# A change to a kernel

A Trainium2 kernel in raw Bass. Each change is traced through the code before it is run; then its result is given, and at the end why.

## The inputs

From the reference program:

~~~python
kernel_name = 'mk_decoder_postln_d1_seqx_r4_85ff9e'
~~~

The reference program's inputs, by name, type and shape:

~~~text
x: float32 [32, 128, 256]
ctx_1024: float32 [32, 128, 256]
L0_attn_W_in: float32 [1024, 256]
L0_attn_W_conv: float32 [512, 1, 4]
L0_attn_b_conv: float32 [512]
L0_attn_W_x: float32 [32, 512]
L0_attn_W_dt: float32 [512, 512]
L0_attn_b_dt: float32 [512]
L0_attn_W_out: float32 [256, 512]
L0_attn_A_log: float32 [512, 16]
L0_attn_D: float32 [512]
L0_xattn_w_q: float32 [256, 256]
L0_xattn_b_q: float32 [256]
L0_xattn_w_k: float32 [256, 256]
L0_xattn_b_k: float32 [256]
L0_xattn_w_v: float32 [256, 256]
L0_xattn_b_v: float32 [256]
L0_xattn_w_o: float32 [256, 256]
L0_xattn_b_o: float32 [256]
L0_ffn_w1: float32 [1024, 256]
L0_ffn_b1: float32 [1024]
L0_ffn_w2: float32 [256, 1024]
L0_ffn_b2: float32 [256]
~~~

## The kernel

This version passes the check below. Parts that the changes do not touch are left out, as marked.

~~~python
import concourse.bass as bass
from concourse import mybir
from contextlib import ExitStack
def decoder_layer(nc, xT_d, x_d, ctxT_d, w_inT_d, w_conv_d, b_conv_d, w_xT_d, w_dtT_d, b_dt_d, w_outT_d,
                  A_log_d, D_d, wq_d, bq_d, wk_d, bk_d, wv_d, bv_d, wo_d, bo_d, w1_d, b1_d, w2_d, b2_d,
                    out_d, x2_d, b_rows_d, wints_d):
    fp32, bf16 = mybir.dt.float32, mybir.dt.bfloat16
    ALU, ACT, AX = mybir.AluOpType, mybir.ActivationFunctionType, mybir.AxisListType
    SEQS, L, DM = x_d.shape
    P = 128
    KM = DM // P
    DI = w_dtT_d.shape[0]
    C = DI // P
    NS = A_log_d.shape[1]
    TAPS = w_conv_d.shape[1]
    B = 4
    TOK = B * L
    TILES = SEQS // B
    H, DH = 16, DM // 16
    HG = 4
    NG = H // HG
    HP = P // DH
    VW = DH + 1
    CT = 32
    FF = w1_d.shape[0]
# ... lines 26 to 32 stand in the diff
    BIG = 2.0 ** 60
    MAGIC = 1.5 * 2.0 ** 23
    MASKED = -4.0e9
    ctx = ExitStack()
    with ctx:
        def sb(name, shape, dt=fp32):
            return ctx.enter_context(nc.sbuf_tensor(name, shape, dt))
        def sem(name):
            return ctx.enter_context(nc.semaphore(name))
# ... lines 42 to 44 left out
        w_out = sb("w_out", [P, C, DM])
        w_att = sb("w_att", [P, 4, KM, DM])
# ... lines 47 to 53 left out
        bv = sb("bv", [P, DM])
        bo = sb("bo", [P, DM])
        b1 = sb("b1", [P, FC])
        identf = sb("identf", [P, P])
# ... lines 58 to 66 left out
        xres = sb("xres", [P, B, DM])
# ... lines 68 to 70 left out
        xg = sb("xg", [P, 2, C, 2, TOK])
# ... lines 72 to 76 left out
        x2all = Bb[:, :, :].rearrange("p n t -> p (n t)").rearrange("p (s d) -> p s d", d=DM)
# ... lines 78 to 82 left out
        r1 = xres
# ... lines 84 to 87 left out
        x1 = sb("x1", [P, DM])
        x1b = sb("x1b", [P, 2, DM])
        x1T = sb("x1T", [P, KM, L])
        qT = x1T
# ... lines 92 to 146 left out
        bank = [ctx.enter_context(nc.psum_tensor(f"bank{i}", [P, 512], fp32)) for i in range(8)]
        pb, ob = bank[0], bank[1]
# ... lines 149 to 151 left out
        sbank = [bank[5], bank[6]]
        ab = bank[7]
# ... lines 154 to 160 left out
        b_stored = sem("b_stored")
        b_spread = [sem(f"b_spread{g}") for g in range(NS // BG)]
        kb_in = [sem("kb_in0"), sem("kb_in1")]
        x2_stored = [sem("x2_stored0"), sem("x2_stored1")]
        x2_back = sem("x2_back")
        out_stored = [sem("out_stored0"), sem("out_stored1")]
        consts = sem("consts")
        blocks_zero = sem("blocks_zero")
        consts_v = sem("consts_v")
# ... lines 170 to 175 left out
        kv_full = sem("kv_full")
# ... lines 177 to 201 left out
        r1_done = sem("r1_done")
# ... lines 203 to 211 left out
        q_copied = sem("q_copied")
        s_full = sem("s_full")
        max_done = sem("max_done")
        exp_done = sem("exp_done")
        pt_full = sem("pt_full")
        pt_copied = sem("pt_copied")
        ot_full = sem("ot_full")
        ot_copied = sem("ot_copied")
# ... lines 220 to 225 left out
        r2_done = sem("r2_done")
# ... lines 227 to 259 left out
        class Tile:
            def __init__(self, r, k):
                self.r, self.k = r, k
                self.t = 2 * r + k
                self.half = r + k // 2
                self.slot = k % 2
            def next(self):
                return Tile(self.r, self.k + 1)
            def prev(self):
                return Tile(self.r, self.k - 1)
        def counted(eng, count):
            eng.reg_add(count, count, 1)
# ... lines 272 to 282 stand in the diff
                    first_product(g, f)
            def sequences(g):
                for b in range(B):
                    second_product(g, b)
            chunks(FIRST)
            with eng.Fori(0, (TILES - 2) // 2) as r:
                for k in range(2):
                    chunks(Tile(r, k + 1))
                    sequences(Tile(r, k))
            chunks(LAST)
            sequences(LAST.prev())
# ... lines 294 to 307 stand in the diff
            for chunk, at in enumerate(DT_AT):
# ... lines 309 to 316 stand in the diff
            c, n = divmod(p + LEAD, NS)
            if c < C:
                return t, c, n
            return (t.next(), 0, n) if has_next else None
# ... lines 321 to 326 left out
        WEIGHTS += [(w_att[:, i, :, :], rows(w)) for i, w in enumerate((wq_d, wk_d, wv_d, wo_d))]
# ... lines 328 to 332 left out
        def _(sp):
            def load_xT(f):
                sp.dma_start(xT[:, f.slot, :, :], rows(xT_d)[:, :, bass.ds(f.t * TOK, TOK)]).then_inc(xT_in[f.slot], 16)
            def load_ctx(f):
                sp.dma_start(ctxT[:, :, :], rows(ctxT_d)[:, :, bass.ds(f.t * TOK, TOK)]).then_inc(ctx_in, 16)
            def load_xres(f):
                sp.dma_start(xres[:, :, :], x_d.rearrange("s l d -> l s d")[:, bass.ds(f.t * B, B), :])\
                    .then_inc(xres_in, 16)
            def store_b(f):
# ... lines 342 to 361 stand in the diff
                        sp.dma_start(KB[DH * h:DH * h + DH, b % 2, m, h, :],
                                     kT[DH * h:DH * h + DH, m, b * L:b * L + L]).then_inc(kb_in[b % 2], 16)
            def store_x2(a, b):
# ... lines 365 to 399 stand in the diff
                sp.dma_start(dst, src).then_inc(weights, 16)
            load_ctx(FIRST)
            load_xres(FIRST)
            sp.wait_ge(wq_copied, 8)
            sp.dma_start(wints_d, wq_flat).then_inc(wq_stored, 16)
# ... lines 405 to 435 stand in the diff
                    sp.wait_ge(x3_done, B * g.t + B)
                    sp.dma_start(out_d.rearrange("s l d -> l s d")[:, bass.ds(B * g.t, B), :], x3[k])\
                        .then_inc(out_stored[k], 16)
            for s in range(2):
                sp.wait_ge(out_stored[s], 16 * TILES // 2)
        @block.gpsimd
        def _(pool):
            nc.gpsimd.memset(identf[:, :], 0.0).then_inc(consts, 1)
            nc.gpsimd.memset(mask[:, :, :], 0.0).then_inc(consts, 1)
            pool.wait_ge(consts, 2)
            nc.gpsimd.affine_select(out=identf[:, :], in_=identf[:, :], compare_op=ALU.not_equal, fill=1.0,
                                    base=0, pattern=[[-1, P]], channel_multiplier=1).then_inc(consts, 1)
            nc.gpsimd.affine_select(out=mask[:, :, :], in_=mask[:, :, :], compare_op=ALU.is_ge, fill=MASKED,
                                    base=0, pattern=[[0, HG], [-1, L]], channel_multiplier=1).then_inc(consts, 1)
            pool.wait_ge(consts, 4)
            nc.gpsimd.tensor_copy(identb[:, :], identf[:, :]).then_inc(consts, 1)
            def silu(f, chunk, has_prev):
# ... lines 453 to 455 left out
                nc.gpsimd.tensor_tensor(xg[:, f.slot, chunk, :, :], zz[:, :, :], sg[:, :, :], ALU.mult)\
                    .then_inc(xg_done, 1)
            def dt_x(t, c):
                pool.wait_ge(dt_done, C * t.t + c + 1)
                nc.gpsimd.tensor_tensor(v[:, c % 2, :], dt[:, c % 2, :], xg[:, t.slot, c, 0, :], ALU.mult)\
                    .then_inc(v_done, 1)
            def drive(t, c, n, first=False):
# ... lines 463 to 467 left out
                if not (first and c == 0 and n < 4):
                    pool.wait_ge(scan_done, s - 3)
                nc.gpsimd.tensor_tensor(u[:, n % 4, :], v[:, c % 2, :], Bb[:, n, :], ALU.mult).then_inc(u_done, 1)
# ... lines 471 to 485 stand in the diff
                                silu(t.next(), chunk, has_prev)
                    at = dt_piece(p)
                    if at and at[1] == 5 and (has_next or not at[2]):
                        dt_x(t.next() if at[2] else t, at[0])
            pool.wait_ge(wq_copied, 8)
            pool.wait_ge(wq_stored, 16)
            nc.gpsimd.memset(KB[:, :, :, :, :], 0.0).then_inc(blocks_zero, 1)
            for c in range(C):
                silu(FIRST, c, False)
            dt_x(FIRST, 0)
# ... lines 496 to 503 stand in the diff
            nc.gpsimd.partition_all_reduce(g2, hmax, P, bass.bass_isa.ReduceOp.max).then_inc(g2_done, 1)
            pool.wait_ge(b2q_done, 1)
            pool.wait_ge(x2_back, 16 * TILES)
            with pool.Fori(0, TILES) as g:
                pool.wait_ge(r3_done, B * g)
                nc.gpsimd.tensor_tensor(x2b, x2all[:, bass.ds(B * g, B), :],
                                        b2q.unsqueeze(1).to_broadcast([P, B, DM]), ALU.add).then_inc(x2b_done, 1)
        @block.scalar
        def _(act):
# ... lines 513 to 515 left out
            for i in range(8):
                act.wait_ge(wq_full, i + 1)
                src = bank[4 + i % 4][:, 0:KM * P].bitcast(bf16)
                if i < 4:
                    nc.scalar.copy(w1q[:, :, 2 * i * P:(2 * i + 2) * P], src.rearrange("p (k f) -> p k f", k=KM))\
                        .then_inc(wq_copied, 1)
                else:
                    nc.scalar.copy(w2q[:, 2 * (i - 4):2 * (i - 4) + 2, :], src.rearrange("p (f o) -> p f o", f=2))\
                        .then_inc(wq_copied, 1)
            def front(f, chunk, piece):
                j = C * f.t + chunk
                if piece == 0:
                    act.wait_ge(xp_full, j + 1)
                    act.wait_ge(conv_step, TAPS * j)
                    nc.scalar.copy(pad[:, :, PAD:], fx[:, :].rearrange("p (b l) -> p b l", b=B)).then_inc(x_copied, 1)
                if piece == 1:
                    act.wait_ge(rp_full, j + 1)
                    act.wait_ge(xg_done, j)
                    nc.scalar.copy(zz[:, 1, :], fr[:, :]).then_inc(res_copied, 1)
# ... lines 535 to 543 left out
            def b_copy(f):
                act.wait_ge(bp_full, f.t + 1)
                act.wait_ge(b_stored, 16 * f.t)
                nc.scalar.copy(b_sb[:, :], fx[0:NS, :]).then_inc(b_copied, 1)
# ... lines 548 to 558 left out
            def keys(t, m, has_prev):
                act.wait_ge(kv_full, C * t.t + KM + m + 1)
# ... lines 561 to 565 left out
            def decay(t, c, n, first=False):
# ... lines 567 to 569 left out
                if not (first and c == 0 and n < 4):
# ... lines 571 to 580 left out
            def exps(i, g):
                act.wait_ge(max_done, NG * i + g + 1)
                for h in range(HG):
                    nc.scalar.activation(Pr[:, g % 2, h, :], sbank[g % 2][:, h * L:h * L + L], ACT.Exp,
                                         bias=nmax[:, g % 2, h:h + 1]).then_inc(exp_done, 1)
            def pt_copy(i, g):
                act.wait_ge(pt_full, NG * i + g + 1)
                nc.scalar.copy(PT[:, g % 2, :, :], pb[:, :].rearrange("p (h l) -> p h l", h=HG)).then_inc(pt_copied, 1)
            def ot_copy(i, g):
                act.wait_ge(ot_full, NG * i + g + 1)
# ... lines 591 to 627 stand in the diff
                    if p in KV_AT and KV_AT[p] >= 2:
                        keys(t, KV_AT[p] - 2, has_prev)
                    if p == B_AT and has_next:
                        b_copy(t.next())
                    at = dt_piece(p)
                    if at and (has_next or not at[2]):
                        dt_stage(t.next() if at[2] else t, *at[:2], has_prev or at[2])
            for c in range(C):
                for piece in (0, 1, 5, 7):
                    front(FIRST, c, piece)
            b_copy(FIRST)
            act.wait_ge(consts_v, N_CONSTS_V)
            for piece in (1, 3):
                dt_stage(FIRST, 0, piece, False)
# ... lines 642 to 650 stand in the diff
                               bank[4 + g % 2][:, :].bitcast(bf16).rearrange("p (k t) -> p k t", k=KM))\
                    .then_inc(xqt_copied, 1)
            act.wait_ge(i1_done, 1)
            act.wait_ge(x2_back, 16 * TILES)
            for g in range(TILES):
                if g:
                    act.wait_ge(xq_done, g)
                nc.scalar.activation(xr, x2all[:, B * g:B * g + B, :].rearrange("p s d -> p (s d)"), ACT.Relu,
# ... lines 659 to 661 left out
            xq_copy(TILES - 1)
            act.wait_ge(i2_done, 1)
            def relu_h(g, f):
                i = FC * g.t + f
                act.wait_ge(h_full, i + 1)
                if f >= 2 or g is not FIRST:
                    act.wait_ge(hq_done, i - 1)
                nc.scalar.activation(hr[:, f % 2, :], bank[f % 4][:, :], ACT.Relu, bias=b1h[:, f:f + 1],
# ... lines 670 to 679 left out
        def _(dve):
# ... lines 681 to 692 left out
                ins.then_inc(wq_step, 1)
                dve.wait_ge(wq_step, steps[0])
# ... lines 695 to 700 stand in the diff
            nc.vector.tensor_scalar(bq[:, :], bq[:, :], float(DH) ** -0.5, None, ALU.mult).then_inc(consts_v, 1)
            dve.wait_ge(consts_a, 1)
            nc.vector.tensor_scalar(A[:, :, :], A[:, :, :], -1.0, None, ALU.mult).then_inc(consts_v, 1)
            for raw, ints, steps_, recip, n_out, wide in ((w1raw, w1i, sw1, rw1, FC, DM), (w2raw, w2i, sw2, rw2, KM, FF)):
# ... lines 705 to 711 left out
            def front(f, chunk, piece):
                j = C * f.t + chunk
                if 1 <= piece <= TAPS:
# ... lines 715 to 721 left out
                    src = pad[:, :, tap:tap + L]
# ... lines 723 to 744 left out
            def values(t, pair, has_prev):
                dve.wait_ge(kv_full, C * t.t + pair + 1)
# ... lines 747 to 772 left out
            def gate(t, c):
                j = C * t.t + c
                dve.wait_ge(sum_done, NP * j + NP)
                nc.vector.scalar_tensor_tensor(y1[:, :], xg[:, t.slot, c, 0, :], Dc[:, c:c + 1], ysum[:, :],
                                               ALU.mult, ALU.add).then_inc(y1_done, 1)
                dve.wait_ge(y1_done, j + 1)
                nc.vector.tensor_tensor(xg[:, t.slot, c, 1, :], y1[:, :], xg[:, t.slot, c, 1, :], ALU.mult)\
                    .then_inc(y_done, 1)
            def residual1(a, b):
# ... lines 782 to 788 stand in the diff
                value = counted(dve, norms[which])
                dve.wait_ge(consts_v, N_CONSTS_V)
                dve.wait_ge(ln_stats[which], value)
                nc.vector.bn_aggr(mv[which][:, :], st[which][:, :]).then_inc(ln_mv[which], 1)
            def normed(which, i, dst, row, done):
                dve.wait_ge(ln_rs[which], i + 1)
                nc.vector.tensor_scalar(dst, row, mv[which][:, 0:1], rs[which][:, :], ALU.subtract, ALU.mult)\
# ... lines 796 to 817 stand in the diff
                    dve.wait_ge(rden_done, i + 1)
# ... lines 819 to 831 stand in the diff
                        dve.wait_ge(x2_stored[b % 2], 16 * (2 * a.t))
                    normed(1, i, x2[:, b % 2, :], r2[:, b % 2, :], x2_done)
                    dve.wait_ge(x2_done, i + 1)
                    nc.vector.tensor_reduce(mxs[:, b:b + 1], x2[:, b % 2, :], AX.X, ALU.max).then_inc(mx_done, 1)
# ... lines 836 to 842 stand in the diff
                    if n % 2 == 0 and n:
                        add_pair(t, c, n // 2 - 1)
                    if n == 0 and (c or has_prev):
# ... lines 846 to 854 stand in the diff
                        for chunk, piece in front_pieces(p):
                            front(t.next(), chunk, piece)
                    at = dt_piece(p)
                    if at and (has_next or not at[2]):
                        dt_stage(t.next() if at[2] else t, *at[:2], has_prev or at[2])
            for c in range(C):
                for piece in (1, 2, 3, 4, 6):
                    front(FIRST, c, piece)
            for piece in (2, 4):
                dt_stage(FIRST, 0, piece, False)
# ... lines 865 to 873 stand in the diff
            link(nc.vector.tensor_scalar(sc1, sw1[:, :], s1, None, ALU.mult))
            link(nc.vector.reciprocal(r8, sc1))
# ... lines 876 to 879 left out
            for o in range(KM):
                ins = nc.vector.tensor_scalar(sw2d[:, o * P:o * P + P], identf[:, :], sw2[:, o:o + 1], None, ALU.mult)
            ins.then_inc(sw2d_done, 1)
            for g in range(TILES):
# ... lines 884 to 889 left out
            with dve.Fori(0, TILES) as g:
                for f in range(FC):
                    dve.wait_ge(hm_full, FC * g + f + 1)
                    nc.vector.tensor_reduce(hm[:, f, bass.ds(g, 1)], bank[f % 4][:, :], AX.X, ALU.max)\
                        .then_inc(hm_done, 1)
            dve.wait_ge(hm_done, FC * TILES)
# ... lines 896 to 922 left out
            def output(g, b):
# ... lines 924 to 928 left out
                nc.vector.tensor_tensor(r3[:, b, :], bank[6 + b % 2][:, 0:DM], sc2, ALU.mult).then_inc(o_scaled, 1)
# ... lines 930 to 934 left out
                dve.wait_ge(consts_v, N_CONSTS_V)
# ... lines 936 to 942 left out
            def output_step(g, b):
# ... lines 944 to 946 left out
                if b == B - 1:
                    rows_out(g, b)
                    dve.wait_ge(out_stored[1 - g.slot], 16 * (g.prev().half + 1))
            ffn_loop(dve, round_h, output_step)
        @block.tensor
        def _(pe):
            mm = nc.tensor.matmul
            pe.wait_ge(consts, 5)
            pe.wait_ge(consts_v, N_CONSTS_V)
# ... lines 956 to 972 left out
            def x_half(f, chunk):
                if chunk == 0:
                    pe.wait_ge(xT_in[f.slot], 16 * (f.half + 1))
# ... lines 976 to 984 left out
            def keys_values(t, i):
                if i == 0:
                    pe.wait_ge(ctx_in, 16 * (t.t + 1))
                if i < 2:
                    for s in range(2):
                        b = 2 * i + s
                        for k in range(KM):
                            ins = mm(fx[:, s * DM:s * DM + DM], ctxT[:, k, b * L:b * L + L], w_att[:, 2, k, :],
                                     start=k == 0, stop=k == KM - 1)
                else:
                    m = i - 2
                    for k in range(KM):
                        ins = mm(fx[:, :], w_att[:, 1, k, m * P:m * P + P], ctxT[:, k, :],
                                 start=k == 0, stop=k == KM - 1)
                ins.then_inc(kv_full, 1)
            def b_proj(f):
                pe.wait_ge(xg_done, C * f.t + C)
                for k in range(C):
                    ins = mm(fx[0:NS, :], w_xb[:, k, :], xg[:, f.slot, k, 0, :], start=k == 0, stop=k == C - 1)
                ins.then_inc(bp_full, 1)
            def dt_proj(t, c):
                for k in range(C):
                    ins = mm(fr[:, :], w_dt[:, k, c * P:c * P + P], xg[:, t.slot, k, 0, :],
                             start=k == 0, stop=k == C - 1)
                ins.then_inc(dtp_full, 1)
            def add_states(t, c, k, has_prev):
# ... lines 1011 to 1013 left out
                    pe.wait_ge(y1_done, C * t.t + c)
                mm(ysum[:, :], identf[:, :], he[:, k % 4, :], start=k == 0, stop=k == NP - 1).then_inc(sum_done, 1)
# ... lines 1016 to 1028 stand in the diff
                if g == 0:
                    pe.wait_ge(q_copied, KM * i + KM)
# ... lines 1031 to 1096 stand in the diff
                    ins.then_inc(wo_full, 1)
            def x_bank_free(t, p, has_next):
                used = [(at, "kv", i) for at, i in KV_AT.items()]
                if has_next:
                    used += [(at, "x", chunk) for chunk, at in enumerate(FRONT_AT)] + [(B_AT, "B", 0)]
                before = sorted(x for x in used if x[0] < p)
                if not before:
                    if t is not FIRST:
# ... lines 1105 to 1107 left out
                if kind == "x":
                    pe.wait_ge(x_copied, C * t.next().t + i + 1)
                elif kind == "kv":
# ... lines 1111 to 1113 left out
            def res_bank_free(t, p, has_next):
                used = [(DT_AT[c], "dt", c) for c in range(1, C)]
                if has_next:
                    used += [(at + 1, "res", chunk) for chunk, at in enumerate(FRONT_AT)]
                before = sorted(x for x in used if x[0] < p)
                _, kind, i = before[-1] if before else (0, "dt", 0)
                if kind == "res":
# ... lines 1121 to 1136 stand in the diff
                                x_bank_free(t, p, has_next)
                                x_half(t.next(), chunk)
                            if piece == 1:
                                res_bank_free(t, p, has_next)
                                res_half(t.next(), chunk)
                    if p in KV_AT:
                        x_bank_free(t, p, has_next)
                        keys_values(t, KV_AT[p])
                    if p == B_AT and has_next:
                        x_bank_free(t, p, has_next)
                        b_proj(t.next())
                    at = dt_piece(p)
                    if at and at[1] == 0 and (has_next or not at[2]):
                        res_bank_free(t, p, has_next)
                        dt_proj(t.next() if at[2] else t, at[0])
            for c in range(C):
                if c:
                    pe.wait_ge(x_copied, c)
                x_half(FIRST, c)
                if c:
                    pe.wait_ge(res_copied, c)
                res_half(FIRST, c)
            pe.wait_ge(x_copied, C)
            b_proj(FIRST)
            pe.wait_ge(res_copied, C)
            dt_proj(FIRST, 0)
# ... lines 1163 to 1171 stand in the diff
                if g >= 2:
                    pe.wait_ge(xqt_copied, g - 1)
                dst = bank[4 + g % 2][:, :].bitcast(bf16).rearrange("p (k t) -> p k t", k=KM)
                for b in range(B):
                    for k in range(KM):
                        ins = nc.tensor.transpose(dst[:, k, b * L:b * L + L], xq[:, b * DM + k * P:b * DM + k * P + P],
                                                  identb[:, :])
                ins.then_inc(xqt_full, 1)
            pe.wait_ge(xqt_copied, TILES)
            mm(bank[5][:, 0:DM], onesf, sw2d, start=True, stop=True).then_inc(sw2_full, 1)
            def products(dst, g, f, full):
                for k in range(KM):
                    ins = mm(dst[:, :], w1q[:, k, f * P:f * P + P], xqT[:, k, bass.ds(g * TOK, TOK)],
                             start=k == 0, stop=k == KM - 1)
                ins.then_inc(full, 1)
            def tile_max(g, first):
                for f in range(FC):
                    if not (first and f < 4):
                        pe.wait_ge(hm_done, FC * g + f - 3)
                    products(bank[f % 4], g, f, hm_full)
            pe.wait_ge(wq_back, 16)
            tile_max(0, True)
            with pe.Fori(1, TILES) as g:
                tile_max(g, False)
            pe.wait_ge(hm_done, FC * TILES)
# ... lines 1197 to 1212 left out
def kernel(x, ctx_1024, L0_attn_W_in, L0_attn_W_conv, L0_attn_b_conv, L0_attn_W_x, L0_attn_W_dt, L0_attn_b_dt,
# ... lines 1214 to 1220 left out
    S, L, D = x.shape
# ... lines 1222 to 1246 left out
~~~

## The check

Each version is built for the chip and then run in the instruction-level simulator with its race detector on. The run must end, and the outputs must be finite and agree with the reference within bounds. A version can fail by a data race, a semaphore race, a deadlock, NaN or inf, wrong values, a read of memory that it has not written, or a refusal by the build. The simulator fills memory that was never written with NaN and refuses most reads of bytes that still belong to an earlier tile.

## Change 1, to the kernel above

~~~diff
--- before.py
+++ after.py
@@ -26,7 +26,7 @@
     FC = FF // P
     PAD = TAPS - 1
     BG = 4
-    N_CONSTS_V = 7
+    N_CONSTS_V = 8
     NP = NS // 2
     LN_EPS = 1e-5
     Q_EPS = 1e-8
@@ -272,11 +272,13 @@
             return eng.snap(count)
         FIRST, LAST = Tile(0, 0), Tile(TILES // 2 - 1, 1)
         def main_loop(eng, step):
-            step(FIRST, True, False)
-            with eng.Fori(0, (TILES - 2) // 2) as r:
-                for k in (1, 2):
-                    step(Tile(r, k), True, True)
-            step(LAST, False, True)
+            step(FIRST, True, False, False)
+            step(FIRST.next(), True, True, False)
+            with eng.Fori(0, (TILES - 4) // 2) as r:
+                for k in (2, 3):
+                    step(Tile(r, k), True, True, True)
+            step(Tile(TILES // 2 - 1, 0), True, True, True)
+            step(LAST, False, True, True)
         def ffn_loop(eng, first_product, second_product):
             def chunks(g):
                 for f in range(FC):
@@ -294,14 +296,15 @@
             sequences(LAST)
         SLOTS = C * NS
         LEAD = 2
-        FRONT_AT = (0, 12, 24, 32)
+        FRONT_AT = (9, 18, 26, 34)
         FRONT_PIECES = 9
-        KV_AT = {2: 0, 18: 1, 44: 2, 46: 3}
-        DT_AT = (51, 7, 19, 34)
+        KV_AT = {1: 0, 16: 1, 46: 2, 48: 3}
+        DT_AT = (51, 2, 21, 36)
         DT_PIECES = 6
-        B_AT = 42
-        ATT_AT = (3, 14, 26, 37)
-        ATT_PIECES = 27
+        B_AT = 44
+        ATT_AT = (3, 19, 35, 51)
+        ATT_PIECES = 37
+        WOUT_AT = (1, 3, 4, 5)
         def front_pieces(p):
             return [(chunk, p - at) for chunk, at in enumerate(FRONT_AT) if 0 <= p - at < FRONT_PIECES]
         def dt_piece(p):
@@ -309,8 +312,18 @@
                 if 0 <= p - at < DT_PIECES:
                     return chunk, p - at, chunk == 0
             return None
-        def att_pieces(p):
-            return [(b, p - at) for b, at in enumerate(ATT_AT) if 0 <= p - at < ATT_PIECES]
+        def att_pieces(t, p, has_prev, has_tail):
+            found = []
+            if has_tail:
+                found += [(t.prev().prev(), b, p + SLOTS - at) for b, at in enumerate(ATT_AT)]
+            if has_prev:
+                found += [(t.prev(), b, p - at) for b, at in enumerate(ATT_AT)]
+            return [x for x in found if 0 <= x[2] < ATT_PIECES]
+        def last_att_pieces():
+            for p in range(ATT_AT[-1] + ATT_PIECES):
+                yield from att_pieces(LAST.next(), p, True, p < SLOTS)
+        def is_first(a):
+            return isinstance(a.t, int) and a.t == 0
         def chunk_before(t, c):
             return (t, c - 1) if c else (t.prev(), C - 1)
         def ahead(t, p, has_next):
@@ -342,20 +355,21 @@
                 sp.wait_ge(b_copied, f.t + 1)
                 sp.dma_start(b_rows_d[bass.ds(f.t, 1), :, :].rearrange("a n t -> (a n) t"), b_sb[:, :])\
                     .then_inc(b_stored, 16)
-                sp.wait_ge(b_stored, 16 * (f.t + 1))
             def spread_b(f, g, first):
+                if g == 0:
+                    sp.wait_ge(b_stored, 16 * (f.t + 1))
                 if not first:
                     sp.wait_ge(u_done, NS * (C * f.t - 1) + BG * (g + 1))
                 sp.dma_start(Bb[:, BG * g:BG * g + BG, :],
                              b_rows_d[bass.ds(f.t, 1), BG * g:BG * g + BG, :].rearrange("a n t -> (a n) t")
                              .partition_broadcast(P)).then_inc(b_spread[g], 16)
-            def key_blocks(a, b, first=False):
+            def key_blocks(a, b):
                 if b == 0:
                     sp.wait_ge(wq_stored, 16)
                     sp.wait_ge(kv_copied, C * a.t + C)
-                    if first:
-                        sp.wait_ge(blocks_zero, 1)
-                if b >= 2 or not first:
+                if b == 0 and is_first(a):
+                    sp.wait_ge(blocks_zero, 1)
+                else:
                     sp.wait_ge(s_full, NG * (B * a.t + b - 1))
                 for m in range(KM):
                     for h in range(HP):
@@ -365,35 +379,36 @@
                 sp.wait_ge(x2_done, B * a.t + b + 1)
                 sp.dma_start(x2_d[bass.ds(B * a.t + b, 1), :, :].rearrange("a l d -> (a l) d"), x2[:, b % 2, :])\
                     .then_inc(x2_stored[b % 2], 16)
-            def step(t, has_next, has_prev, load=True):
-                a = t.prev()
-                if load:
+            def step(t, has_next, has_prev, has_tail):
+                if not isinstance(t.t, int) or t.t + 2 < TILES:
                     if has_prev:
                         sp.wait_ge(b_copied, t.t + 1)
                     load_xT(t.next().next())
                 if has_prev:
+                    a = t.prev()
+                    key_blocks(a, 1)
+                    if has_tail:
+                        store_x2(a.prev(), 2)
                     key_blocks(a, 2)
+                    if has_tail:
+                        store_x2(a.prev(), 3)
+                    key_blocks(a, 3)
                     store_x2(a, 0)
-                    key_blocks(a, 3)
+                if has_next:
+                    store_b(t.next())
+                    sp.wait_ge(kv_full, C * t.t + C)
+                    load_ctx(t.next())
+                    spread_b(t.next(), 0, False)
+                key_blocks(t, 0)
+                if has_next:
+                    spread_b(t.next(), 1, False)
+                if has_prev:
+                    store_x2(a, 1)
                     sp.wait_ge(x1_done, B * t.t)
                     load_xres(t)
-                    store_x2(a, 1)
-                if has_next:
-                    sp.wait_ge(kv_full, C * t.t + C)
-                    load_ctx(t.next())
-                    store_b(t.next())
-                    spread_b(t.next(), 0, False)
-                    spread_b(t.next(), 1, False)
-                key_blocks(t, 0, not has_prev)
-                if has_prev:
-                    store_x2(a, 2)
                 if has_next:
                     spread_b(t.next(), 2, False)
-                key_blocks(t, 1, not has_prev)
-                if has_next:
                     spread_b(t.next(), 3, False)
-                if has_prev:
-                    store_x2(a, 3)
             load_xT(FIRST)
             load_xT(FIRST.next())
             for dst, src in WEIGHTS:
@@ -405,31 +420,29 @@
             store_b(FIRST)
             for g in range(NS // BG):
                 spread_b(FIRST, g, True)
-            step(FIRST, True, False)
-            with sp.Fori(0, (TILES - 4) // 2) as r:
-                for k in (1, 2):
-                    step(Tile(r, k), True, True)
-            step(Tile(TILES // 2 - 2, 1), True, True)
-            step(Tile(TILES // 2 - 2, 2), True, True, load=False)
-            step(LAST, False, True, load=False)
+            main_loop(sp, step)
+            def x2_from_dram(first, last):
+                for slot in range(2):
+                    sp.wait_ge(x2_stored[slot], 16 * B * last // 2)
+                for g in range(first, last):
+                    sp.dma_start(x2all[:, B * g:B * g + B, :],
+                                 x2_d.rearrange("s l d -> l s d")[:, B * g:B * g + B, :]).then_inc(x2_back, 16)
             sp.wait_ge(u_done, NS * C * TILES)
             sp.dma_start(b2, b2_d.partition_broadcast(P)).then_inc(b2_in, 16)
-            for s in range(2):
-                sp.wait_ge(x2_stored[s], 16 * (SEQS - B) // 2)
-            for g in range(TILES - 1):
-                sp.dma_start(x2all[:, B * g:B * g + B, :],
-                             x2_d.rearrange("s l d -> l s d")[:, B * g:B * g + B, :]).then_inc(x2_back, 16)
-            for b in range(2, B):
-                key_blocks(LAST, b)
-                store_x2(LAST, b - 2)
-            for b in range(2, B):
-                store_x2(LAST, b)
+            x2_from_dram(0, TILES - 2)
+            key_blocks(LAST, 1)
+            store_x2(LAST.prev(), 2)
+            key_blocks(LAST, 2)
+            store_x2(LAST.prev(), 3)
+            x2_from_dram(TILES - 2, TILES - 1)
+            key_blocks(LAST, 3)
+            store_x2(LAST, 0)
+            store_x2(LAST, 1)
             sp.wait_ge(s_full, NG * SEQS)
             sp.dma_start(wq_flat, wints_d).then_inc(wq_back, 16)
-            for s in range(2):
-                sp.wait_ge(x2_stored[s], 16 * SEQS // 2)
-            sp.dma_start(x2all[:, SEQS - B:, :], x2_d.rearrange("s l d -> l s d")[:, SEQS - B:, :])\
-                .then_inc(x2_back, 16)
+            store_x2(LAST, 2)
+            store_x2(LAST, 3)
+            x2_from_dram(TILES - 1, TILES)
             with sp.Fori(0, TILES // 2) as r:
                 for k in range(2):
                     g = Tile(r, k)
@@ -471,15 +484,14 @@
             def x1_bias(a, b):
                 pool.wait_ge(x1_done, B * a.t + b + 1)
                 nc.gpsimd.tensor_tensor(x1b[:, b % 2, :], x1[:, :], bo[:, :], ALU.add).then_inc(x1b_done, 1)
-            def step(t, has_next, has_prev):
+            def step(t, has_next, has_prev, has_tail):
                 for p in range(SLOTS):
                     at = ahead(t, p, has_next)
                     if at:
                         drive(*at, first=not has_prev and at[0] is t)
-                    if has_prev:
-                        for b, piece in att_pieces(p):
-                            if piece == 5:
-                                x1_bias(t.prev(), b)
+                    for a, b, piece in att_pieces(t, p, has_prev, has_tail):
+                        if piece == 6:
+                            x1_bias(a, b)
                     if has_next:
                         for chunk, piece in front_pieces(p):
                             if piece == 8:
@@ -496,8 +508,9 @@
             for n in range(LEAD):
                 drive(FIRST, 0, n, first=True)
             main_loop(pool, step)
-            for b in range(B):
-                x1_bias(LAST, b)
+            for a, b, piece in last_att_pieces():
+                if piece == 6:
+                    x1_bias(a, b)
             pool.wait_ge(run_max, TILES)
             nc.gpsimd.partition_all_reduce(g1, mxs[:, B:B + 1], P, bass.bass_isa.ReduceOp.max).then_inc(g1_done, 1)
             pool.wait_ge(hmax_done, 1)
@@ -591,37 +604,37 @@
                 nc.scalar.copy(OTs[:, g, :], ob[:, 0:L]).then_inc(ot_copied, 1)
             def attention(a, b, n):
                 i = B * a.t + b
-                if n == 3:
+                if n == 4:
                     norm(0, i)
-                if n == 6:
+                if n == 7:
                     act.wait_ge(x1T_full, i + 1)
-                    nc.scalar.copy(x1T[:, :, :], pb[:, 0:KM * L].rearrange("p (k l) -> p k l", k=KM))\
+                    nc.scalar.copy(x1T[:, :, :], ab[:, 0:KM * L].rearrange("p (k l) -> p k l", k=KM))\
                         .then_inc(x1T_copied, 1)
-                if n == 8:
+                if n == 9:
                     act.wait_ge(q_full, i + 1)
                     for m in range(KM):
-                        nc.scalar.activation(qT[:, m, :], ob[:, m * L:m * L + L], ACT.Identity,
+                        nc.scalar.activation(qT[:, m, :], ab[:, m * L:m * L + L], ACT.Identity,
                                              bias=bq[:, m:m + 1], scale=float(DH) ** -0.5).then_inc(q_copied, 1)
-                if 15 <= n < 15 + NG:
-                    ot_copy(i, n - 15)
-                if 13 <= n < 13 + NG:
-                    pt_copy(i, n - 13)
-                if 11 <= n < 11 + NG:
-                    exps(i, n - 11)
-                if n == 22:
+                for g in range(NG):
+                    if n == 12 + 2 * g:
+                        exps(i, g)
+                    if n == 15 + 2 * g:
+                        pt_copy(i, g)
+                    if n == 18 + 2 * g:
+                        ot_copy(i, g)
+                if n == 30:
                     act.wait_ge(ont_full, i + 1)
                     nc.scalar.copy(OnT, ab[:, 0:KM * L].rearrange("p (k l) -> p k l", k=KM))\
                         .then_inc(ont_copied, 1)
-                if n == 25:
+                if n == 34:
                     norm(1, i)
-            def step(t, has_next, has_prev):
+            def step(t, has_next, has_prev, has_tail):
                 for p in range(SLOTS):
                     at = ahead(t, p, has_next)
                     if at:
                         decay(*at, first=not has_prev and at[0] is t)
-                    if has_prev:
-                        for b, piece in att_pieces(p):
-                            attention(t.prev(), b, piece)
+                    for at in att_pieces(t, p, has_prev, has_tail):
+                        attention(*at)
                     if has_next:
                         for chunk, piece in front_pieces(p):
                             front(t.next(), chunk, piece)
@@ -642,9 +655,8 @@
             for n in range(LEAD):
                 decay(FIRST, 0, n, first=True)
             main_loop(act, step)
-            for p in range(SLOTS):
-                for b, piece in att_pieces(p):
-                    attention(LAST, b, piece)
+            for at in last_att_pieces():
+                attention(*at)
             def xq_copy(g):
                 act.wait_ge(xqt_full, g + 1)
                 nc.scalar.copy(xqT[:, :, g * TOK:g * TOK + TOK],
@@ -695,6 +707,7 @@
             nc.vector.memset(eps[:, :], LN_EPS).then_inc(consts_v, 1)
             nc.vector.memset(pad[:, :, 0:PAD], 0.0).then_inc(consts_v, 1)
             nc.vector.memset(mxs[:, B:B + 1], 0.0).then_inc(consts_v, 1)
+            nc.vector.memset(ob[:, 0:L], 0.0).then_inc(consts_v, 1)
             nc.vector.memset(Va[:, :, :, :, :], 1.0).then_inc(consts_v, 1)
             nc.vector.memset(dA[:, :, :].rearrange("p s (b l) -> p (s b) l", b=B)[:, :, 0:1], 0.0).then_inc(consts_v, 1)
             dve.wait_ge(weights, ALL_WEIGHTS)
@@ -782,7 +795,7 @@
                 dve.wait_ge(wout_full, B * a.t + b + 1)
                 if b == 0:
                     dve.wait_ge(xres_in, 16 * (a.t + 1))
-                nc.vector.tensor_tensor(r1[:, b, :], bank[b % 2][:, 0:DM], xres[:, b, :],
+                nc.vector.tensor_tensor(r1[:, b, :], sbank[b % 2][:, 0:DM], xres[:, b, :],
                                         ALU.add).then_inc(r1_done, 1)
             def norm(which, row):
                 nc.vector.bn_stats(st[which][:, :], row).then_inc(ln_stats[which], 1)
@@ -796,22 +809,22 @@
                     .then_inc(done, 1)
             def attention(a, b, n):
                 i = B * a.t + b
-                if 1 <= n <= B and b == 0:
-                    residual1(a, n - 1)
-                if n == 2:
+                if b == 0 and n - 1 in WOUT_AT:
+                    residual1(a, WOUT_AT.index(n - 1))
+                if n == 3:
                     if b == 0:
-                        dve.wait_ge(r1_done, B * a.t + 2)
+                        dve.wait_ge(r1_done, B * a.t + 1)
                     norm(0, r1[:, b, :])
-                if n == 4:
-                    if b:
+                if n == 5:
+                    if b or not is_first(a):
                         dve.wait_ge(x1b_done, i)
                     normed(0, i, x1[:, :], r1[:, b, :], x1_done)
-                if 10 <= n < 10 + NG:
-                    g = n - 10
+                if n in (11, 13, 15, 17):
+                    g = (n - 11) // 2
                     dve.wait_ge(s_full, NG * i + g + 1)
                     nc.vector.tensor_reduce(nmax[:, g % 2, :], sbank[g % 2][:, :].rearrange("p (h l) -> p h l", h=HG),
                                             AX.X, ALU.max, negate=True).then_inc(max_done, 1)
-                if n == 20:
+                if n == 28:
                     dve.wait_ge(oq_full, i + 1)
                     heads = ab[:, :].rearrange("p (h w) -> p h w", h=H)
                     nc.vector.reciprocal(rden[:, :].unsqueeze(2), heads[:, :, DH:DH + 1]).then_inc(rden_done, 1)
@@ -819,13 +832,13 @@
                     nc.vector.tensor_tensor(On.rearrange("p (h d) -> p h d", h=H), heads[:, :, 0:DH],
                                             rden[:, :].unsqueeze(2).to_broadcast([P, H, DH]), ALU.mult)\
                         .then_inc(on_done, 1)
-                if n == 24:
+                if n == 33:
                     dve.wait_ge(wo_full, i + 1)
                     dve.wait_ge(x1b_done, i + 1)
                     nc.vector.tensor_tensor(r2[:, b % 2, :], ab[:, 0:DM], x1b[:, b % 2, :], ALU.add).then_inc(r2_done, 1)
                     dve.wait_ge(r2_done, i + 1)
                     norm(1, r2[:, b % 2, :])
-                if n == 26:
+                if n == 36:
                     if b >= 2:
                         dve.wait_ge(x2_stored[b % 2], 16 * (2 * a.t + b // 2))
                     else:
@@ -836,7 +849,7 @@
                     if b == B - 1:
                         dve.wait_ge(mx_done, i + 1)
                         nc.vector.tensor_reduce(mxs[:, B:B + 1], mxs[:, :], AX.X, ALU.max).then_inc(run_max, 1)
-            def step(t, has_next, has_prev):
+            def step(t, has_next, has_prev, has_tail):
                 for p in range(SLOTS):
                     c, n = divmod(p, NS)
                     scan(t, c, n, has_prev)
@@ -846,9 +859,8 @@
                         add_pair(*chunk_before(t, c), NP - 1)
                     if n == 2 and (c or has_prev):
                         gate(*chunk_before(t, c))
-                    if has_prev:
-                        for b, piece in att_pieces(p):
-                            attention(t.prev(), b, piece)
+                    for at in att_pieces(t, p, has_prev, has_tail):
+                        attention(*at)
                     if p in KV_AT and KV_AT[p] < 2:
                         values(t, KV_AT[p], has_prev)
                     if has_next:
@@ -865,9 +877,8 @@
             main_loop(dve, step)
             add_pair(LAST, C - 1, NP - 1)
             gate(LAST, C - 1)
-            for p in range(SLOTS):
-                for b, piece in att_pieces(p):
-                    attention(LAST, b, piece)
+            for at in last_att_pieces():
+                attention(*at)
             dve.wait_ge(g1_done, 1)
             link(nc.vector.tensor_scalar(s1, g1, Q_EPS, 1.0 / 255.0, ALU.max, ALU.mult))
             nc.vector.reciprocal(i1, s1).then_inc(i1_done, 1)
@@ -1016,13 +1027,12 @@
             def out_proj(a, b):
                 if b == 0:
                     pe.wait_ge(y_done, C * a.t + C)
-                    pe.wait_ge(pt_copied, NG * B * a.t)
-                elif b == 1:
-                    pe.wait_ge(ot_copied, NG * B * a.t)
-                else:
+                if b < 2 and not is_first(a):
+                    pe.wait_ge(exp_done, HG * (NG * B * a.t + b - 1))
+                if b >= 2:
                     pe.wait_ge(r1_done, B * a.t + b - 1)
                 for k in range(C):
-                    ins = mm(bank[b % 2][:, 0:DM], xg[:, a.slot, k, 1, b * L:b * L + L],
+                    ins = mm(sbank[b % 2][:, 0:DM], xg[:, a.slot, k, 1, b * L:b * L + L],
                              w_out[:, k, :], start=k == 0, stop=k == C - 1)
                 ins.then_inc(wout_full, 1)
             def scores(b, i, half_i, g):
@@ -1031,66 +1041,64 @@
                     pe.wait_ge(kb_in[b % 2], 16 * H * half_i)
                 if g >= 2:
                     pe.wait_ge(exp_done, HG * (NG * i + g - 1))
+                elif b == 0:
+                    pe.wait_ge(r1_done, i + 3 + g)
                 m, half = g // 2, g % 2
                 mm(sbank[g % 2][:, :], qT[:, m, :], KB[:, b % 2, m, HG * half:HG * half + HG, :], start=True, stop=False)
                 mm(sbank[g % 2][:, :], identb[:, :], mask[:, :, :], start=False, stop=True).then_inc(s_full, 1)
             def transpose_exps(i, g):
                 pe.wait_ge(exp_done, HG * (NG * i + g + 1))
-                if g:
-                    pe.wait_ge(pt_copied, NG * i + g)
+                pe.wait_ge(pt_copied, NG * i + g)
                 for h in range(HG):
                     ins = nc.tensor.transpose(pb[:, h * L:h * L + L], Pr[:, g % 2, h, :], identf[:, :])
                 ins.then_inc(pt_full, 1)
             def weigh_values(a, b, i, g):
                 pe.wait_ge(pt_copied, NG * i + g + 1)
-                if g:
-                    pe.wait_ge(ot_copied, NG * i + g)
+                pe.wait_ge(ot_copied, NG * i + g)
                 for h in range(HG):
                     ins = mm(ob[CT * h:CT * h + VW, 0:L], Va[:, a.slot, b, HG * g + h, :], PT[:, g % 2, h, :],
                              start=True, stop=True)
                 ins.then_inc(ot_full, 1)
             def attention(a, b, n):
                 i = B * a.t + b
-                if n < B and b == 0:
-                    out_proj(a, n)
-                if n == 5:
+                if b == 0 and n in WOUT_AT:
+                    out_proj(a, WOUT_AT.index(n))
+                if n == 6:
                     pe.wait_ge(x1_done, i + 1)
-                    if b == 0:
-                        pe.wait_ge(r1_done, B * a.t + 3)
-                    else:
-                        pe.wait_ge(pt_copied, NG * i)
+                    if b or not is_first(a):
+                        pe.wait_ge(r2_done, i - 1)
                     for k in range(KM):
-                        ins = nc.tensor.transpose(pb[:, k * L:k * L + L], x1[:, k * P:k * P + P], identf[:, :])
+                        ins = nc.tensor.transpose(ab[:, k * L:k * L + L], x1[:, k * P:k * P + P], identf[:, :])
                     ins.then_inc(x1T_full, 1)
-                if n == 7:
+                if n == 8:
                     pe.wait_ge(x1T_copied, i + 1)
-                    if b:
-                        pe.wait_ge(ot_copied, NG * i)
-                    else:
-                        pe.wait_ge(r1_done, B * a.t + B)
                     for m in range(KM):
                         for k in range(KM):
-                            ins = mm(ob[:, m * L:m * L + L], w_att[:, 0, k, m * P:m * P + P], x1T[:, k, :],
+                            ins = mm(ab[:, m * L:m * L + L], w_att[:, 0, k, m * P:m * P + P], x1T[:, k, :],
                                      start=k == 0, stop=k == KM - 1)
                     ins.then_inc(q_full, 1)
-                if 14 <= n < 14 + NG:
-                    weigh_values(a, b, i, n - 14)
-                if 12 <= n < 12 + NG:
-                    transpose_exps(i, n - 12)
-                if 9 <= n < 9 + NG:
-                    scores(b, i, 2 * a.t + b // 2 + 1, n - 9)
-                if n == 19:
+                for g in range(NG):
+                    if n == 17 + 2 * g:
+                        weigh_values(a, b, i, g)
+                    if n == 14 + 2 * g:
+                        transpose_exps(i, g)
+                    if n == 10 + 2 * g:
+                        scores(b, i, 2 * a.t + b // 2 + 1, g)
+                if n == 26:
                     pe.wait_ge(ot_copied, NG * i + NG)
-                    pe.wait_ge(r2_done, i)
+                    if b < B - 1 or not (isinstance(a.t, int) and a.t == TILES - 1):
+                        pe.wait_ge(q_copied, KM * (i + 2))
+                    else:
+                        pe.wait_ge(r2_done, i)
                     for g in range(NG):
                         ins = nc.tensor.transpose(ab[:, g * L:g * L + L], OTs[:, g, :], identf[:, :])
                     ins.then_inc(oq_full, 1)
-                if n == 21:
+                if n == 29:
                     pe.wait_ge(on_done, i + 1)
                     for k in range(KM):
                         ins = nc.tensor.transpose(ab[:, k * L:k * L + L], On[:, k * P:k * P + P], identf[:, :])
                     ins.then_inc(ont_full, 1)
-                if n == 23:
+                if n == 32:
                     pe.wait_ge(ont_copied, i + 1)
                     for k in range(KM):
                         ins = mm(ab[:, 0:DM], OnT[:, k, :], w_att[:, 3, k, :], start=k == 0, stop=k == KM - 1)
@@ -1121,16 +1129,15 @@
                     pe.wait_ge(res_copied, C * t.next().t + i + 1)
                 else:
                     pe.wait_ge(dt_done, C * t.t + i + 1)
-            def step(t, has_next, has_prev):
+            def step(t, has_next, has_prev, has_tail):
                 for p in range(SLOTS):
                     c, n = divmod(p, NS)
                     if n % 2 and n > 1:
                         add_states(t, c, n // 2 - 1, has_prev)
                     if n == 1 and (c or has_prev):
                         add_states(*chunk_before(t, c), NP - 1, True)
-                    if has_prev:
-                        for b, piece in att_pieces(p):
-                            attention(t.prev(), b, piece)
+                    for at in att_pieces(t, p, has_prev, has_tail):
+                        attention(*at)
                     if has_next:
                         for chunk, piece in front_pieces(p):
                             if piece == 0:
@@ -1163,9 +1170,8 @@
             pe.wait_ge(b_copied, 1)
             main_loop(pe, step)
             add_states(LAST, C - 1, NP - 1, True)
-            for p in range(SLOTS):
-                for b, piece in att_pieces(p):
-                    attention(LAST, b, piece)
+            for at in last_att_pieces():
+                attention(*at)
             pe.wait_ge(sw2d_done, 2)
             for g in range(TILES):
                 pe.wait_ge(xq_done, g + 1)
~~~

### Trace

1. The hunks, in order.
- `N_CONSTS_V` goes from 7 to 8.
- `main_loop` peels two tiles at each end and passes `has_tail`.
- Slot tables: `FRONT_AT`, `KV_AT`, `DT_AT`, `B_AT` and `ATT_AT` move, pieces go from 27 to 37, `WOUT_AT` is new. `att_pieces` lets a tile's attention run into the next step. `last_att_pieces` and `is_first` are new.
- SP: the `b_stored` wait moves to `spread_b`, the `key_blocks` waits change, `step` is reordered, `x2_from_dram` drains the tail.
- Pool: `x1_bias` at piece 6.
- ACT: x1T and q are read from `ab` (bank 7), and pieces are respaced.
- DVE: a memset of `ob[:, 0:L]`, residuals from `sbank`, a new `x1b_done` condition.
- PE: `out_proj` goes to `sbank` (banks 5, 6), x1T and q go to `ab`, with new waits.

2. Constants. `consts_v` increments: eps, pad, mxs, ob, Va, dA, bq, A make 8, which matches. VectorE may write fp32 to PSUM (the Trainium skill's PSUM page).
Is the memset needed? `ot_copy` reads `ob[:, 0:L]` on 128 partitions, while `weigh_values` writes 17 rows from each `CT * h`. `out_proj` and q no longer fill bank 1, so the gap rows come from the memset alone. PE waits `consts_v` first, so the rows are zero before any transpose of `OTs`. Closed.

3. Tile walk. Steps run on 0, 1, then the loop pairs 2r+2 and 2r+3 up to TILES-3, then TILES-2 and TILES-1. Step 1 has no tail. Step 2 has tile 0's tail. Taking 64 slots (C=4, NS=16), starts 3, 19, 35, 51 give an even spacing of 16 across tiles.
Tail pieces are b=2, n=p+29 (p 0..7) and b=3, n=p+13 (p 0..23). Both continue exactly where the previous step stopped. `last_att_pieces` runs p 0..87 and finishes LAST b=3 at n=36. In the loop `is_first` is false for tile 0's tail, but those pieces have b of 2 or 3, where `if b or not is_first(a)` does not depend on it. `Tile(R,0).prev()` has k=-1: half R-1, slot 1, correct.

4. Bank 7. Sequence i uses it at n=6..9 and 26..33, and i+1 uses it at 22..25 on i's clock. Can these collide?
- i+1's x1T waits `r2_done, i`, so i-1's projection has been read.
- i's oq waits `q_copied, KM * (i + 2)`, so i+1's q has been read.
- i+2's x1T at 38 waits `r2_done, i+1`, so i's read at 33 is past.
The last sequence has no successor and waits `r2_done, i`. At a shared p the tail entry comes first in the list, and it needs ACT's n=9 of i+1, one slot earlier. Neither collision nor cycle.

5. Banks 5 and 6. `out_proj` idx 0 at n=1 waits `exp_done` HG*(NG*i-1), covering g=2 of i-1, the last user of bank 5. Idx 1 waits HG*NG*i, covering g=3. Idx 2 and 3 wait for residuals 0 and 1. Scores of b=0 wait `r1_done` i+3 and i+4, residuals 2 and 3.
For b>0, scores g<2 print no such wait. PE's own `transpose_exps(i-1, 3)` (n=20 of i-1, n=4 of i) already waited for that exp. Ordered.

6. In the attention, banks 0 and 1 now have one use each: `pt_copied, NG*i+g` and `ot_copied, NG*i+g` guard every write there. Pr, PT and nmax have two slots.
- exps(g) at 12+2g follows pt_copy(g-2) at 11+2g.
- pt_copy(g) at 15+2g follows ot_copy(g-2) at 14+2g.
- Max g follows `s_full`, whose score waited for exp g-2.
All closed.

7. x1 is a single buffer. It is written at n=5 after `x1b_done, i`, so pool's read of i-1 is done. PE's read of i-1 precedes the scores DVE has already waited for. `x1b[b%2]` for i+2 is written at 38, after r2 of i at 33, through `x1_done`. qT aliases x1T: the write for i+1 follows `x1T_full`, which PE raises after the scores of i.
For residuals, norm of b=0 waits `r1_done` B*t+1. For b=1..3, DVE has since waited `s_full`, which PE raised after `r1_done` i+4.

8. Va. Does the overlap let values of tile t overwrite what tile t-2's tail still reads? Pair 0 at p=1 writes b 0 and 1, both finished. Pair 1 at p=16 writes b 2 and 3. The last `weigh_values` of b=3 is n=23, p=10, and DVE waits its `oq_full` at n=28, p=15. That is one slot to spare. Further lines of `values` are left out, and nothing is assumed about them.

9. SP in a middle step t, as the slot at which each wait can pass: keys 1 at p=3, x2 store (t-2, 2) at 7, keys 2 at 19, store (t-2, 3) at 23, keys 3 at 35, store (a, 0) at 39, `b_copied` 44, `kv_full` 48, keys (t, 0) 51, store (a, 1) 55, `x1_done` 56, spread 2 at 58, spread 3 at 61.
The sequence is monotone, and consumers come later (KB of b=1 at 29, of b=3 at 61). The kT rewrite at 46 follows keys 3, though its wait is left out. KB slots: `s_full, NG*(B*t+b-1)` covers sequence b-2 each time. No cycle.

10. fx bank order is 1 kv, 9 x, 16 kv, 18, 26, 34 x, 44 B, 46 and 48 kv. fr order is 2 dt, 10, 19 res, 21 dt, 27, 35 res, 36 dt, 51 dt. The helper functions sort these positions, and each copier's slot precedes the next product. Silu of chunk 3 falls at p=42, before `b_proj` at 44. Silu of chunk 0 at p=17 follows the last `out_proj` at p=8. Its wait is left out.

11. x2 drain. Could `x2_stored` reach 32*(TILES-2) through a later store? Slot 0 also receives b=0 of TILES-2. That row is written only after DVE waits `16 * (2 * a.t)`, which is all earlier stores, so its store cannot stand in for one. The next call needs 32*(TILES-1), with nothing newer issued. x2all overwrites Bb after all of `u_done`. `x2_back` totals 16*TILES, as ACT expects. Stores 0 and 1 of LAST precede the `s_full` wait, so rows 2 and 3 can be written.

12. `store_b` lost its wait, but `spread_b` g=0 waits `b_stored` on the same queue before any DRAM read.

13. No fault found. The riskiest new access is bank 7 shared by two sequences in flight. It is closed by `pe.wait_ge(q_copied, KM * (i + 2))` together with `pe.wait_ge(r2_done, i - 1)`. What remains uncertain is left-out lines of `values`, `keys` and `silu` under the new slots. A pass is forecast.

Verdict before the run: it passes the check (chance of passing: 85 in 100).

### Result

The version passed the check.

## Why change 1 passed

A near version read memory that it had not written, or went out of bounds:

~~~text
RuntimeError: Attempt to read data for psum tensor bank1 (id: 2) accessed memory that's partially uninitialized
~~~

From that version to this one:

~~~diff
--- before.py
+++ after.py
@@ -27,5 +27,5 @@
     PAD = TAPS - 1
     BG = 4
-    N_CONSTS_V = 7
+    N_CONSTS_V = 8
     NP = NS // 2
     LN_EPS = 1e-5
@@ -708,4 +708,5 @@
             nc.vector.memset(pad[:, :, 0:PAD], 0.0).then_inc(consts_v, 1)
             nc.vector.memset(mxs[:, B:B + 1], 0.0).then_inc(consts_v, 1)
+            nc.vector.memset(ob[:, 0:L], 0.0).then_inc(consts_v, 1)
             nc.vector.memset(Va[:, :, :, :, :], 1.0).then_inc(consts_v, 1)
             nc.vector.memset(dA[:, :, :].rearrange("p s (b l) -> p (s b) l", b=B)[:, :, 0:1], 0.0).then_inc(consts_v, 1)
~~~

The place most likely to break is bank 1, which is `ob`. `ot_copy` reads `ob[:, 0:L]` on all 128 partitions. `weigh_values` writes only `ob[CT * h:CT * h + VW, 0:L]`, 17 rows from each multiple of 32, so 4 × 15 = 60 rows stay untouched.

In the kernel before the change those rows were covered by `out_proj`, which used `bank[b % 2]`, and by the q product into `ob[:, m * L:m * L + L]`. The change moves these to `sbank` and `ab`, which leaves the gap rows without a writer.

`nc.vector.memset(ob[:, 0:L], 0.0)` is the new writer. It counts into `consts_v`, whose increments become 8, and PE waits `pe.wait_ge(consts_v, N_CONSTS_V)` before any product, so `ot_full` and the copy come later.

The near version lacks exactly the memset and the raised count. Its message names `bank1` as partially uninitialized. It does not name the reading instruction, which is likely the first `ot_copy`. The deciding rule, no read of unwritten PSUM, comes from the check and the message. That VectorE may write fp32 PSUM comes from the Trainium skill's PSUM page. Whether stale gap rows would matter on a chip was not run.

The trace in hindsight. The forecast was right. Step 2 decided it: the gap rows "come from the memset alone", and PE waits for it. Step 9 is false in one number: "spread 2 at 58". Its wait needs 12 drives of chunk 3, the last being slot 48 + 11 = 59, issued `LEAD` = 2 earlier, so 57; the order stays monotone after 56. Steps 8, 9 and 10 leaned partly on left-out lines (of `values`, `keys` and `silu`). The pass settles those doubts for the simulator only.

To carry over. When products are moved out of a PSUM bank, check whether a remaining reader covers more partitions than the remaining writers, and whether the moved products were what had written the difference.
